# State-space scan, per-token head attention and two routed expert layers

A Trainium2 kernel in raw Bass, and a series of changes to it. Each change is traced through the code, then its result is given.

The kernel keeps 4096 tokens of 128 channels in `x_all` as 32 tiles of 128, worked in eight groups of four tiles. It normalises, runs a 16-state scan whose products the tensor engine sums in PSUM, then adds attention across heads; beside these, two expert layers each route every token to two of eight experts in 72 blocks. GPSIMD gathers token rows from `rows_dram` and scatters results to `res_dram`; the sync queue loads those results back into four pairs of slots named by `results`, where `weight` scales them and `combine` adds them to `x_all`. The second normalisation applies two layer norms in a row, with `rstd` and then `rstd2`. Order between engines comes from explicit semaphores such as `s_back`, `s_scl`, `s_x1` and `s_var`, with `Steps` counting same-engine completions.

## The inputs

The reference program's inputs, by name, type and shape:

~~~text
L0_attn_x: float32 [16, 256, 128]
L0_attn_A_log: float32 [128, 16]
L0_attn_D_param: float32 [128]
L0_attn_W_bc: float32 [128, 32]
L0_attn_W_dt: float32 [128, 64]
L0_attn_W_dtproj: float32 [64, 128]
L0_attn_b_dtproj: float32 [128]
L0_ffn_gate_w: float32 [8, 128]
L0_ffn_w1: float32 [8, 128, 512]
L0_ffn_b1: float32 [8, 512]
L0_ffn_w2: float32 [8, 512, 128]
L0_ffn_b2: float32 [8, 128]
L1_attn_W_Q: float32 [128, 128]
L1_attn_W_K: float32 [128, 128]
L1_attn_W_V: float32 [128, 128]
L1_ffn_gamma: float32 [128]
L1_ffn_beta: float32 [128]
L1_ffn_Wg: float32 [8, 128]
L1_ffn_bg: float32 [8]
L1_ffn_W1: float32 [8, 512, 128]
L1_ffn_b1: float32 [8, 512]
L1_ffn_W2: float32 [8, 128, 512]
L1_ffn_b2: float32 [8, 128]
~~~

## The kernel

This version passes the check below. Parts that the changes do not touch are left out, as marked.

~~~python
from contextlib import ExitStack
import concourse.bass as bass
from concourse import mybir
ALU = mybir.AluOpType
ACT = mybir.ActivationFunctionType
AX_X = mybir.AxisListType.X
F32, F16, BF16 = mybir.dt.float32, mybir.dt.float16, mybir.dt.bfloat16
I32, U32 = mybir.dt.int32, mybir.dt.uint32
P = 128
SEQ, SLEN, D = 16, 256, 128
NTOK = SEQ * SLEN
TILES = NTOK // P
GROUPS = 8
TG = TILES // GROUPS
GC = TG * P
NS = 16
RANK = 64
NE = 8
HID = 512
HC = HID // P
HEADS, HD = 16, 8
LN_EPS = 1e-5
TOP_EPS = (1e-9, 1e-8)
BLOCKS = 72
TICKS = ((0, 7, 10, 11, 11, 11, 11, 11), (9,) * GROUPS)
LATE = 6
WINDOW = 4
CR = 4
PR = 4
SUMLAG = 3
FETCHED = 3
BPG = 9
QKV = 2
EXPS = 7
DRAIN = 7
BACK = 4
FR = 3
DOWN = 4
XIN = 4
XR = 8
RR = 4
AHEAD = 4
PAIRS = 2 * TILES
CHUNK = 8
CHUNKS = PAIRS // CHUNK
POOL_HIGH = (1, 4, 6)
assert BLOCKS >= 2 * TILES + NE - 1 and all(sum(t) == BLOCKS for t in TICKS) and BLOCKS % XR == 0 and XR % 2 == 0 and BLOCKS % RR == 0
CLOSE = sum(TICKS[0][:-1]) + NS
class Steps:
    def __init__(self, eng, sem):
        self.eng, self.sem, self.n = eng, sem, 0
    def done(self, ins):
        ins.then_inc(self.sem, 1)
        self.n += 1
    def wait(self):
        self.eng.wait_ge(self.sem, self.n)
    def seq(self, ins):
        self.done(ins)
        self.wait()
def build(nc, a, out):
    ctx = ExitStack()
    with ctx:
        def sb(name, shape, dt=F32):
            return ctx.enter_context(nc.sbuf_tensor(name, shape, dt))
        def ps(name, shape, dt=F32):
            return ctx.enter_context(nc.psum_tensor(name, shape, dt))
        def sem(name):
            return ctx.enter_context(nc.semaphore(name))
        def dram(name, shape, dt):
            return nc.dram_tensor(name, shape, dt, kind="Internal").ap()
        rows_dram = [dram(f"rows{l}", [NTOK, 2 * D], F16) for l in range(2)]
        NRES = 2 * NTOK
# ... lines 73 to 131 left out
        s_late = sem("s_late")
        s_b1T, s_b1h, s_b1p, s_b2p = sem("s_b1T"), sem("s_b1h"), sem("s_b1p"), sem("s_b2p")
        s_w2 = sem("s_w2")
        s_stage = [sem(f"s_stage{i}") for i in range(8)]
# ... lines 136 to 138 left out
        s_low1, s_high1, s_inv, s_idx = sem("s_low1"), sem("s_high1"), sem("s_inv"), sem("s_idx")
        s_row = [sem(f"s_row{i}") for i in range(XR)]
        s_sent = [sem(f"s_sent{i}") for i in range(RR)]
        s_back = [sem(f"s_back{i}") for i in range(BACK)]
        s_out = sem("s_out")
        s_pool = sem("s_pool")
        s_act = sem("s_act")
        s_dve = sem("s_dve")
        s_const = sem("s_const")
        s_aexp = sem("s_aexp")
        s_avec = sem("s_avec")
        s_whi, s_wlo = sem("s_whi"), sem("s_wlo")
        s_var, s_rstd = sem("s_var"), sem("s_rstd")
        s_xn = sem("s_xn")
        s_xnT = sem("s_xnT")
        s_xT = sem("s_xT")
        s_lg = sem("s_lg")
        s_bc, s_parts = sem("s_bc"), sem("s_parts")
        s_low, s_lowout = sem("s_low"), sem("s_lowout")
        s_pre = sem("s_pre")
        s_abs, s_relu = sem("s_abs"), sem("s_relu")
        s_soft = sem("s_soft")
        s_delta = sem("s_delta")
        s_mask, s_rank = sem("s_mask"), sem("s_rank")
        s_expin, s_expout = sem("s_expin"), sem("s_expout")
# ... lines 164 to 212 left out
        SMALL = 22
        def group(g):
            return bass.ds(g * GC, GC)
        def tile(g, t):
            return bass.ds(g * GC + t * P, P)
        def col(i):
            return bass.ds(i, 1)
        def ticks_of(l, g):
            return range(sum(TICKS[l][:g]), sum(TICKS[l][:g + 1]))
        def inverted_at(c):
            return 3 + 2 * c
        def po_of(l, b):
            return pb[:, 3, 0:D] if l == 1 and b % 2 else po[:, 0:D]
        def turned(par):
            return ph[:, 0, :] if par else py
        def logs(g):
            return tmp_b if g % 2 else tmp_a
        def results(l, i):
            return big[:, i * GC:(i + 1) * GC] if l else decay[:, i, :]
        def highs(e, c):
            for i in range(CHUNK):
                q = c * CHUNK + i
                ins = e.tensor_scalar(high_one[:, c % 2, i, :], count_h[:, 0:BLOCKS], at_f[:, 1, q:q + 1],
                                      float(P * (q + 1)), ALU.is_equal, ALU.mult)
            return ins
        def block_at(tick, lag):
            b = tick - lag
            return b if 0 <= b < BLOCKS else None
        def c_row(at):
            return c_ring[:, at % CR - 2, :] if at % CR >= 2 else work[:, at % CR, :]
        def product_row(at):
            return work[:, 2 + at % PR, :]
# ... lines 245 to 253 left out
        def experts_of(e):
            values = {}
            def of(b):
                if b not in values:
                    values[b] = e.value_load(eid[0:1, col(b)], min_val=0, max_val=NE - 1)
                return values[b]
            return of
        @block.sync
        def _(e):
# ... lines 263 to 278 left out
            for dst, src in small:
                e.dma_start(dst, src).then_inc(s_small, 16)
            def experts(i):
                l, n = i // NE, i % NE
                if i >= 8:
                    e.wait_ge(s_wlo, i - 7)
                e.dma_start(stage[:, i % 8, 0:HID], a[f"w1_{l}"][n]).then_inc(s_stage[i % 8], 16)
            for i in range(8):
                experts(i)
            def second(l):
                for n in range(0, NE, 2):
                    at = (l * NE + n) * HID
                    e.dma_start(w2f[:, at:at + 2 * HID].rearrange("p (n h) -> p n h", n=2),
                                a[f"w2_{l}"][n:n + 2].rearrange("n p h -> p n h")).then_inc(s_w2, 16)
            second(0)
            for dst, src in ((wqkv[:, :], a["wqkv"]), (gb[:, 0, :], a["gamma"].to_broadcast([P, D])),
                             (gb[:, 1, :], a["beta"].to_broadcast([P, D]))):
                e.dma_start(dst, src).then_inc(s_late, 16)
            for l in range(2):
                for g in range(GROUPS):
# ... lines 299 to 301 left out
                    if l == 0:
                        e.wait_ge(s_cT, g + 1)
                        e.dma_start(c_dram[:, group(g)], c_stage[112:128, g % 2, :]).then_inc(s_cst[g % 2], 16)
                        experts(8 + g)
                for k in range(2):
# ... lines 307 to 323 left out
                for turn_ in range(0, GROUPS // BACK):
                    for q in range(BACK):
                        g = turn_ * BACK + q
                        e.wait_ge(s_x1, g + (1 + l * GROUPS))
                        for k in range(2):
                            e.dma_start(results(l, 2 * q + k).rearrange("p (t c) -> p t c", t=TG),
                                        res_dram[l][bass.ds(g * GC + k * NTOK, GC), :].rearrange(
                                            "(t p) c -> p t c", p=P)).then_inc(s_back[q], 16)
        @block.gpsimd
        def _(e):
# ... lines 334 to 352 left out
            for k in range(2):
                st.seq(e.affine_select(out=chosen[:, :], in_=chosen[:, :], compare_op=ALU.not_equal, fill=1.0,
                                       base=-64 * k, pattern=[[-1, 2 * NE * HC]], channel_multiplier=1))
            e.memset(eid[:, :], 0).then_inc(s_const, 1)
            e.wait_ge(s_small, 16 * SMALL)
            e.tensor_copy(b2_parts[0:2 * NE, :], b2_raw[0:2 * NE, :])
            st.seq(e.tensor_copy(b2_parts[64:64 + 2 * NE, :], b2_raw[64:64 + 2 * NE, :]))
            e.tensor_tensor(b2_parts[64:64 + 2 * NE, :], b2_raw[64:64 + 2 * NE, :], b2_parts[64:64 + 2 * NE, :],
                            ALU.subtract).then_inc(s_b2p, 1)
            e.wait_ge(s_b2p, 1)
            def rows_low(l, g):
                e.wait_ge(s_rhi, l * GROUPS + g + 1)
                hi, lo = (rows[:, g % 2, :, k * D:(k + 1) * D] for k in range(2))
                e.tensor_tensor(lo, (xf if l else xn)[:, g * TG:(g + 1) * TG, :], hi, ALU.subtract).then_inc(s_rlo, 1)
            for i in range(2 * NE):
                if i % 2 == 0:
                    rows_low(0, i // 2)
                e.wait_ge(s_whi, i + 1)
                sl = slice(i * HID, (i + 1) * HID)
                e.tensor_tensor(w1l[:, sl], stage[:, i % 8, 0:HID], w1h[:, sl], ALU.subtract).then_inc(s_wlo, 1)
            e.wait_ge(s_wlo, 2 * NE)
            e.memset(starts, 0.0).then_inc(s_zero, 1)
            for l in range(2):
# ... lines 376 to 387 left out
                def indices_in(l):
                    for k in range(2):
                        e.wait_ge(s_rout[k], 16 * (GROUPS // 2) * (l + 1))
                    e.wait_ge(s_idx, l + 1)
                def fetch(b):
                    at = l * BLOCKS + b
                    if at >= XR:
                        e.wait_ge(s_xr, (at - XR) // 2 + 1)
                    e.indirect_dma_start(xrow[:, b % XR, :], None, rows_dram[l],
                                         bass.IndirectOffsetOnAxis(row_of[:, b:b + 1], 0)).then_inc(s_row[b % XR], 16)
                def send(b):
                    e.wait_ge(s_res, l * BLOCKS + b + 1)
                    e.indirect_dma_start(res_dram[l], bass.IndirectOffsetOnAxis(pair_of[:, b:b + 1], 0),
                                         res[:, b % RR, :], None, bounds_check=NRES - 1,
                                         oob_is_err=False).then_inc(s_sent[b % RR], 16)
                def blocks_tick(tick):
                    if tick + AHEAD < BLOCKS:
                        fetch(tick + AHEAD)
                    if (b := block_at(tick, DOWN + 2)) is not None:
                        send(b)
                def weigh(at):
                    e.wait_ge(s_c[at % CR], 16 * (at // CR + 1))
                    e.wait_ge(s_scan, at + 1 + NS)
                    e.tensor_tensor(product_row(at), product_row(at), c_row(at), ALU.mult).then_inc(s_prod, 1)
                for at in range(NS, GROUPS * NS) if l == 0 else ():
                    if at == NS + FETCHED:
                        indices_in(0)
                        for b in range(AHEAD):
                            fetch(b)
                    if (tick := tick_at(at // NS, at % NS)) is not None:
                        blocks_tick(tick)
                    weigh(at)
                if l == 1:
                    indices_in(1)
                    for b in range(AHEAD):
                        fetch(b)
                for tick in range(BLOCKS + DRAIN) if l else range(CLOSE, BLOCKS + DRAIN):
                    blocks_tick(tick)
        @block.scalar
        def _(e):
            st = Steps(e, s_act)
            e.sem_inc(s_v, 1)
            e.wait_ge(s_small, 16 * SMALL)
            e.activation(avec[:, :], cols[:, 2:2 + NS], ACT.Exp).then_inc(s_aexp, 1)
            def rstd_of(n):
                e.wait_ge(s_var, n)
                e.activation(rstd[:, :], vare[:, :], ACT.Sqrt).then_inc(s_rstd, 1)
            def weight(l, g):
                q = g % BACK
                e.wait_ge(s_topw, l + 1)
                e.wait_ge(s_back[q], g // BACK * 32 + (32 + l * (32 * GROUPS // BACK)))
                for k in range(2):
                    for t in range(TG):
                        at = results(l, 2 * q + k)[:, t * D:(t + 1) * D]
                        ins = e.activation(at, at, ACT.Identity, scale=topw[:, k, col(g * TG + t)])
                    ins.then_inc(s_scl, 1)
            def gate_exp(n):
                e.wait_ge(s_expin, n)
                e.activation(logits_all, logits_all, ACT.Exp).then_inc(s_expout, 1)
            rstd_of(1)
            def channels_out(g):
                e.wait_ge(s_xnT, g + 1)
                e.copy(xT[:, group(g)], py).then_inc(s_xT, 1)
            def low_out(g):
                e.wait_ge(s_low, g + 1)
                if g > 0:
                    e.wait_ge(s_pre, g)
                e.copy(low, pb[0:RANK, 2, :]).then_inc(s_lowout, 1)
            def c_out(g):
                e.wait_ge(s_bc, g + 1)
                if g >= 2:
                    e.wait_ge(s_cst[g % 2], 16 * (g // 2))
                e.copy(c_stage[96:128, g % 2, :], pb[96:128, 1, :]).then_inc(s_cT, 1)
            def softplus(g):
                e.wait_ge(s_pre, g + 1)
# ... lines 463 to 472 left out
            def weights_high(i):
                e.wait_ge(s_stage[i % 8], 32 if i >= NE else 16)
                sl = slice(i * HID, (i + 1) * HID)
                e.copy(w1h[:, sl], stage[:, i % 8, 0:HID]).then_inc(s_whi, 1)
            def rows_high(l, g):
# ... lines 478 to 481 left out
                if g >= 2:
                    e.wait_ge(s_rout[g % 2], 16 * (g // 2 + l * GROUPS // 2))
                e.copy(rows[:, g % 2, :, 0:D], (xf if l else xn)[:, g * TG:(g + 1) * TG, :]).then_inc(s_rhi, 1)
            e.wait_ge(s_b1T, 1)
            e.copy(b1_parts[:, :], pb[:, 0, 0:P]).then_inc(s_b1h, 1)
            channels_out(0)
            for g in range(GROUPS):
# ... lines 489 to 497 left out
            def table_for(function):
                st.seq(e.activation(table[:, :], avec[0:1, 0:1], function))
            def decay_of(g, n):
                e.wait_ge(s_scan, g * NS + (n + 1))
                inner = [v.rearrange("p (s t) -> p s t", t=SLEN)[:, :, 1:SLEN] for v in (decay[:, n, :], big[:, group(g)])]
                e.activation(inner[0], inner[1], ACT.Exp, scale=avec[:, n:n + 1]).then_inc(s_a, 1)
            def block_in(l, b):
                pair = (l * BLOCKS + b) // 2
                e.wait_ge(s_xr, pair + 1)
                if pair >= 2:
                    e.wait_ge(s_l1, 2 * pair - 2)
                e.copy(xrT[:, pair % 2, :], px[:, 0:4 * D]).then_inc(s_xrout, 1)
            def block_gelu(l, b):
                at = l * BLOCKS + b
                e.wait_ge(s_l1, at + 1)
                if at >= FR:
                    e.wait_ge(s_l2, at - FR + 1)
                e.activation(hid_f[:, b % FR, :], ph[:, b % 2, :], ACT.Gelu).then_inc(s_gelu, 1)
            def block_out(l, b):
                at = l * BLOCKS + b
                e.wait_ge(s_l2, at + 1)
                e.wait_ge(s_sent[b % RR], 16 * (at // RR))
                e.copy(res[:, b % RR, :], po_of(l, b)).then_inc(s_res, 1)
# ... lines 521 to 527 left out
            def scan_group(g, due):
                for n in range(NS):
                    if (tick := tick_at(g, n)) is not None:
                        blocks_tick(0, tick)
                    if n % WINDOW == 0 and 0 < g * NS + n <= (GROUPS - 1) * NS:
                        due.extend(range(g * NS + n - WINDOW, g * NS + n))
                    if due and (tick is None or tick % 2 == 0):
                        for at in due:
                            decay_of(at // NS + 1, at % NS)
                        due.clear()
                        if g > 0:
                            table_for(ACT.Gelu)
                if g == GROUPS - 1:
                    for tick in range(CLOSE, BLOCKS + DRAIN):
                        blocks_tick(0, tick)
            e.wait_ge(s_wlo, 2 * NE)
            e.wait_ge(s_avec, 1)
            for n in range(NS):
                decay_of(0, n)
            due = []
            for g in range(GROUPS):
                scan_group(g, due)
            for g in range(GROUPS):
                weight(0, g)
            rstd_of(2)
            def normalise(g):
                for t in range(TG):
                    ins = e.activation(work_all[:, tile(g, t)], x_all[:, tile(g, t)], ACT.Identity,
                                       bias=ntmp[:, col(g * TG + t)], scale=rstd[:, col(g * TG + t)])
                ins.then_inc(s_xn, 1)
            e.wait_ge(s_norm, 1)
            normalise(0)
            normalise(1)
            e.wait_ge(s_var, 3)
            e.activation(rstd2, var2, ACT.Sqrt).then_inc(s_rstd, 1)
            for pair in range(0, GROUPS // 2 - 1):
                for par in range(2):
                    g = pair * 2 + par
                    e.wait_ge(s_xnT, g + (GROUPS + 1))
                    e.copy(xT[:, group(g)], turned(par)).then_inc(s_xT, 1)
                    normalise(g + 2)
            for g in range(GROUPS - 2, GROUPS):
                e.wait_ge(s_xnT, g + (GROUPS + 1))
                e.copy(xT[:, group(g)], turned(g % 2)).then_inc(s_xT, 1)
            for g in range(GROUPS):
                rows_high(1, g)
            gate_exp(2)
            def v_out(g):
                e.wait_ge(s_qkv, g + 2)
                if g >= 2:
                    e.wait_ge(s_tran, g)
                e.copy(v_of[g % 2].rearrange("p (t c h) -> p t c h", t=TG, c=HD),
                       pb[:, 2, :].rearrange("p (t h c) -> p t c h", t=TG, c=HD)).then_inc(s_v, 1)
            def head_exps(g):
                for k, at in enumerate((q_of[g % 2], work[:, 1, :])):
                    e.wait_ge(s_qks, g * 2 + (k + 2))
                    e.activation(at, at, ACT.Exp).then_inc(s_qke, 1)
# ... lines 585 to 599 left out
            for g in range(GROUPS + 2):
                if g < GROUPS:
                    weight(1, g)
                if g >= 2:
                    e.wait_ge(s_x1, g - 2 + (GROUPS + BACK + 1))
                    e.dma_start(out[bass.ds((g - 2) * GC, GC), :].rearrange("(t p) d -> p t d", p=P),
                                x[:, bass.ds((g - 2) * TG, TG), :]).then_inc(s_out, 16)
            e.wait_ge(s_out, 16 * GROUPS)
        @block.tensor
        def _(e):
            e.sem_inc(s_qkv, 1)
            e.wait_ge(s_const, 1)
            e.wait_ge(s_small, 16 * SMALL)
            def to_channels(src, g, dst=py):
                for t in range(TG):
                    ins = e.transpose(dst[:, t * P:(t + 1) * P], src[:, tile(g, t)], idf[:, :])
                ins.then_inc(s_xnT, 1)
            def gate_logits(l, g, src):
                for t in range(TG):
                    at = (g * TG + t) * NE
                    ins = e.matmul(po[:, at:at + NE], src[:, tile(g, t)], gate1[:, :] if l else gate[:, 0, :],
                                   start=True, stop=True)
                ins.then_inc(s_lg, 1)
            def ranks(l):
                e.wait_ge(s_mask, l + 1)
                e.matmul(pb[:, 0, 0:TILES * NE], upper[:, :], mask[:, :], start=True, stop=True)
                e.matmul(pb[:, 1, 0:TILES * NE], ones[:, :], mask[:, :], start=True, stop=True).then_inc(s_rank, 1)
            e.transpose(pb[:, 0, 0:P], b1[:, :], idf[:, :])
            e.matmul(pb[:, 0, P:P + NE], gbc[:, 1:2].to_broadcast([P, P]), gate[:, 1, :], start=True, stop=True)\
                .then_inc(s_b1T, 1)
            e.wait_ge(s_xn, 1)
            to_channels(work_all, 0)
            for g in range(GROUPS):
                e.wait_ge(s_xT, g + 1)
                if g > 0:
                    e.wait_ge(s_lowout, g)
                e.matmul(pb[0:RANK, 2, :], wdt[:, :], xT[:, group(g)], start=True, stop=True).then_inc(s_low, 1)
                if g > 0:
                    e.wait_ge(s_parts, g)
                    e.wait_ge(s_cT, g)
                e.matmul(pb[:, 1, :], wbc[:, :], xT[:, group(g)], start=True, stop=True).then_inc(s_bc, 1)
                gate_logits(0, g, xT)
                if g + 1 < GROUPS:
# ... lines 643 to 645 left out
                if g > 0:
                    e.wait_ge(s_relu, g)
                e.matmul(ph[:, 0, :], wdp[:, :], low, start=True, stop=True).then_inc(s_pre, 1)
            ranks(0)
            e.wait_ge(s_slot, 1)
            def spread(g, n, bank, ready, c):
                e.matmul(pb[:, bank, :], pick[:, c + n:c + n + 1].to_broadcast([96, P]), parts[0:96, group(g)],
                         start=True, stop=True).then_inc(ready, 1)
            def b_row(g, n):
                at = g * NS + n
                if at >= 3:
                    e.wait_ge(s_scan, NS + at - 2)
                spread(g, n, at % 3, s_bb, 0)
            def y_sum(g, n):
                e.wait_ge(s_prod, g * NS + (n + 1))
                if n == 0:
                    e.wait_ge(s_att, g + 1)
                e.matmul(py, idf[:, :], product_row(g * NS + n), start=(n == 0), stop=(n == NS - 1))\
                    .then_inc(s_ysum, 1)
# ... lines 665 to 719 left out
            def to_tokens(g):
                e.wait_ge(s_yT, g + 1)
                for t in range(TG):
                    ins = e.transpose(py[:, t * P:(t + 1) * P], yT[:, t * P:(t + 1) * P], idf[:, :])
                ins.then_inc(s_yTT, 1)
            def scan_group(g, expert):
                for n in range(NS):
                    if n + 2 < NS:
                        b_row(g, n + 2)
                    elif g + 1 < GROUPS:
                        b_row(g + 1, n + 2 - NS)
                    for c in range(CHUNKS):
                        if inverted_at(c) == g * NS + n:
                            invert(0, c)
                    if n == LATE and g == 1:
                        e.wait_ge(s_b1p, 1)
                        e.wait_ge(s_b2p, 1)
                        e.wait_ge(s_w2, 8 * NE)
                    if n < SUMLAG and g > 0:
                        y_sum(g - 1, NS - SUMLAG + n)
                    if n == SUMLAG and g > 0:
                        to_tokens(g - 1)
                    if n == SUMLAG + 1:
                        y_sum(g, 0)
                    if n > SUMLAG:
                        y_sum(g, n - SUMLAG)
                    if (tick := tick_at(g, n)) is not None:
                        blocks_tick(0, tick, expert)
                if g == GROUPS - 1:
                    for n in range(NS - SUMLAG, NS):
                        y_sum(g, n)
                    for tick in range(CLOSE, BLOCKS + DRAIN):
                        blocks_tick(0, tick, expert)
                    to_tokens(g)
# ... lines 754 to 780 left out
            def head_group(g, expert):
                for i, tick in enumerate(ticks_of(1, g)):
                    blocks_tick(1, tick, expert)
                    if i == QKV and g + 1 < GROUPS:
                        head_products(g + 1)
# ... lines 786 to 796 left out
        def _(e):
            st = Steps(e, s_dve)
            e.sem_inc(s_scan, NS)
            e.sem_inc(s_x1, BACK)
            for free in (s_delta, s_att, s_qks, s_tran):
                e.sem_inc(free, 1)
            def stats_of(src, g):
                for t in range(TG):
                    ins = e.bn_stats(stats[:, bass.ds(g * TG + t, 1), :].rearrange("p a c -> p (a c)"),
                                     src[:, tile(g, t)])
                return ins
            def moments(n):
                m_even, q_even, m_odd, q_odd = (stats[:, :, i] for i in (1, 2, 4, 5))
                e.tensor_tensor(mean[:, :], m_even, m_odd, ALU.add)
                st.seq(e.tensor_tensor(ntmp[:, :], m_even, m_odd, ALU.subtract))
                st.seq(e.tensor_tensor(ntmp[:, :], ntmp[:, :], ntmp[:, :], ALU.mult))
                st.seq(e.tensor_tensor(vare[:, :], q_even, q_odd, ALU.add))
                e.tensor_scalar(mean[:, :], mean[:, :], 0.5, None, ALU.mult)
                st.seq(e.tensor_scalar(vare[:, :], vare[:, :], 1.0 / D, LN_EPS, ALU.mult, ALU.add))
                e.scalar_tensor_tensor(out=vare[:, :], in0=ntmp[:, :], scalar=0.25, in1=vare[:, :],
                                       op0=ALU.mult, op1=ALU.add).then_inc(s_var, 1)
                e.wait_ge(s_rstd, n)
                st.seq(e.reciprocal(rstd[:, :], rstd[:, :]))
                st.seq(e.tensor_tensor(ntmp[:, :], rstd[:, :], rstd[:, :], ALU.mult))
                st.seq(e.tensor_tensor(ntmp[:, :], ntmp[:, :], vare[:, :], ALU.mult))
                st.seq(e.tensor_scalar(ntmp[:, :], ntmp[:, :], -0.5, 1.5, ALU.mult, ALU.add))
                st.seq(e.tensor_tensor(rstd[:, :], rstd[:, :], ntmp[:, :], ALU.mult))
            def normalise(dst, src, g):
                for t in range(TG):
                    ins = e.tensor_scalar(dst[:, tile(g, t)], src[:, tile(g, t)],
                                          mean[:, col(g * TG + t)],
                                          rstd[:, col(g * TG + t)], ALU.subtract, ALU.mult)
                return ins
            def lows(l, c):
                if c >= 2:
                    e.wait_ge(s_inv, l * CHUNKS + c - 1)
                for i in range(CHUNK):
                    q = c * CHUNK + i
                    e.tensor_scalar(low_one[:, c % 2, i, :], count_h[:, :], at_f[:, 0, q:q + 1], None,
                                    ALU.is_equal)
                if l == 0 or c in POOL_HIGH:
                    e.wait_ge(s_high1, POOL_HIGH.index(c) + CHUNKS + 1 if l else c + 1)
                else:
                    st.seq(highs(e, c))
# ... lines 841 to 843 left out
            def rows_at(l):
                e.wait_ge(s_inv, (l + 1) * CHUNKS)
                v = po[:, 0:BLOCKS]
                st.seq(e.tensor_scalar(empty, v, 0.0, float(NRES + P), ALU.is_equal, ALU.mult))
                st.seq(e.scalar_tensor_tensor(out=pair_of[:, :], in0=v, scalar=float(-P), in1=empty,
                                              op0=ALU.add, op1=ALU.add))
                e.tensor_scalar(row_of[:, :], pair_of[:, :], NTOK - 1, None, ALU.bitwise_and).then_inc(s_idx, 1)
            def route(l):
                full, scratch = [P, TILES, NE], [0]
                def place(n):
                    scratch[0] += n
                    return work_all[:, scratch[0] - n:scratch[0]]
                def tk(v):
                    return v.rearrange("p (t k) -> p t k", t=TILES)
# ... lines 858 to 877 left out
                e.tensor_tensor(logits[:, :, :], logits[:, :, :], top[:, :, 0:1].to_broadcast(full),
                                ALU.subtract).then_inc(s_expin, 1)
                e.wait_ge(s_rank, l + 1)
                rank, tot = tk(pb[:, 0, 0:TILES * NE]), tk(pb[:, 1, 0:TILES * NE])
# ... lines 882 to 903 left out
                hits3 = hits[0:1, :].rearrange("p (b k) -> p b k", b=BLOCKS)
                st.seq(e.tensor_tensor(hits3, count[0:1, 0:BLOCKS].unsqueeze(2).to_broadcast([1, BLOCKS, NE]),
                                       ends[0:1, :].unsqueeze(1).to_broadcast([1, BLOCKS, NE]), ALU.is_ge))
                st.seq(e.tensor_reduce(hit[0:1, :], hits3, AX_X, ALU.add))
                e.tensor_scalar(eid[:, :], hit[0:1, :], float(NE - 1), None, ALU.min).then_inc(s_slot, 1)
                for c in range(CHUNKS if l else 0):
                    lows(l, c)
                e.wait_ge(s_expout, l + 1)
                e.tensor_reduce(sums, logits[:, :, :], AX_X, ALU.add)
                st.seq(e.tensor_tensor(spare, second, logits[:, :, :], ALU.mult))
                st.seq(e.tensor_reduce(second_e, spare, AX_X, ALU.add))
                st.seq(e.scalar_tensor_tensor(out=sums, in0=sums, scalar=TOP_EPS[l], in1=second_e,
                                              op0=ALU.mult, op1=ALU.add))
                st.seq(e.tensor_scalar(sums, sums, 1.0, None, ALU.add))
                st.seq(e.reciprocal(topw[:, 0, :], sums))
                e.tensor_tensor(topw[:, 1, :], topw[:, 0, :], second_e, ALU.mult).then_inc(s_topw, 1)
                e.wait_ge(s_topw, l + 1)
            def combine(l, turn_, q):
                g = turn_ * BACK + q
                for k in range(2):
                    e.wait_ge(s_scl, (l * GROUPS + g) * 2 + k + 1)
                    ins = e.tensor_tensor(x_all[:, group(g)], x_all[:, group(g)], results(l, 2 * q + k), ALU.add)
                    if k == 0:
                        st.seq(ins)
                ins.then_inc(s_x1, 1)
                e.wait_ge(s_x1, g + (BACK + 1 + l * GROUPS))
            for i in range(XIN):
                e.wait_ge(s_x[i], 16)
                for g in range(i * GROUPS // XIN, (i + 1) * GROUPS // XIN):
                    st.done(stats_of(x_all, g))
            st.wait()
            moments(1)
            e.wait_ge(s_const, 1)
            e.tensor_copy(row_f[:, :], row_i)
            e.tensor_copy(count_h[:, :], count_i)
            st.seq(e.tensor_copy(count[:, :], count_i))
            e.wait_ge(s_aexp, 1)
            e.tensor_scalar(avec[:, :], avec[:, :], -1.0, None, ALU.mult).then_inc(s_avec, 1)
            def scan_input(g):
                e.wait_ge(s_bc, g + 1)
                pg, left = parts[0:96, group(g)], hid[0:96, 0, :]
                st.seq(e.tensor_copy(pg, pb[0:96, 1, :]))
                e.tensor_tensor(left, pb[0:96, 1, :], pg, ALU.subtract).then_inc(s_parts, 1)
                e.wait_ge(s_parts, g + 1)
                e.tensor_copy(parts[32:64, group(g)], hid[32:64, 0, :])
                st.seq(e.tensor_copy(parts[64:96, group(g)], hid[64:96, 0, :]))
                st.seq(e.tensor_tensor(hid[64:96, 0, :], hid[64:96, 0, :], parts[64:96, group(g)], ALU.subtract))
                st.seq(e.tensor_copy(parts[64:96, group(g)], hid[64:96, 0, :]))
            def above_zero(g):
                e.wait_ge(s_abs, g + 1)
                e.tensor_scalar(big[:, group(g)], ph[:, 0, :], cols[:, 0:1], 0.0, ALU.add, ALU.max).then_inc(s_relu, 1)
            def soft(g, log):
                e.wait_ge(s_soft, g + 1)
                e.wait_ge(s_relu, g + 1)
                e.tensor_tensor(big[:, group(g)], big[:, group(g)], log, ALU.add).then_inc(s_delta, 1)
                st.seq(e.engine_nop())
            AHEAD = 2
            for g in range(AHEAD):
                normalise(work_all, x_all, g).then_inc(s_xn, 1)
            e.wait_ge(s_b1h, 1)
            e.tensor_tensor(b1_parts[64:128, :], pb[64:128, 0, 0:P], b1_parts[64:128, :], ALU.subtract)
            e.tensor_tensor(bgate[:, :], bgate[:, :], pb[:, 0, P:P + NE], ALU.add)
            e.tensor_scalar(gate1[:, :], gate[:, 1, :], gbc[:, 0:1], None, ALU.mult).then_inc(s_b1p, 1)
            scan_input(0)
            above_zero(0)
            for pair in range(0, GROUPS // 2 - 1):
                g = pair * 2
                normalise(work_all, x_all, g + 2).then_inc(s_xn, 1)
                scan_input(g + 1)
                above_zero(g + 1)
                normalise(work_all, x_all, g + 3).then_inc(s_xn, 1)
                scan_input(g + 2)
                for k in range(2):
                    soft(g + k, logs(k))
                above_zero(g + 2)
# ... lines 979 to 983 left out
            e.wait_ge(s_lg, GROUPS)
            st.seq(e.tensor_copy(logits_all, po[:, 0:TILES * NE]))
            route(0)
            def block_out(l, b):
                at = l * BLOCKS + b
                e.wait_ge(s_l2, at + 1)
                if at >= RR:
                    e.wait_ge(s_sent[b % RR], 16 * (at // RR))
                e.tensor_copy(res[:, b % RR, :], po[:, 0:D]).then_inc(s_res, 1)
            def blocks_tick(l, tick):
                if (b := block_at(tick, DOWN + 1)) is not None:
                    block_out(l, b)
            dx = work[:, 6, :]
            def drive(g, n):
                at = g * NS + n
                e.wait_ge(s_bb, at + 1)
                e.tensor_tensor(pb[:, at % 3, :], dx, pb[:, at % 3, :], ALU.mult).then_inc(s_bx, 1)
            def scan(g, n):
                at = g * NS + n
# ... lines 1003 to 1008 left out
            def weigh(g, n):
                at = g * NS + n
                e.wait_ge(s_c[at % CR], 16 * (at // CR + 1))
                e.wait_ge(s_scan, g * NS + (n + 1 + NS))
                e.tensor_tensor(product_row(at), product_row(at), c_row(at), ALU.mult).then_inc(s_prod, 1)
            def begin_scan(g):
                st.seq(e.tensor_tensor(dx, big[:, group(g)], xT[:, group(g)], ALU.mult))
                drive(g, 0)
            def skip_in(g):
                e.wait_ge(s_ysum, (g + 1) * NS)
                e.scalar_tensor_tensor(out=yT, in0=xT[:, group(g)], scalar=cols[:, 1:2], in1=py,
                                       op0=ALU.mult, op1=ALU.add).then_inc(s_yT, 1)
            def end_scan(g):
                e.wait_ge(s_yTT, g + 1)
                e.tensor_tensor(x_all[:, group(g)], x_all[:, group(g)], py, ALU.add).then_inc(s_att, 1)
            def scan_group(g):
                for n in range(NS):
                    if n + 1 < NS:
                        drive(g, n + 1)
                    if (tick := tick_at(g, n)) is not None:
                        blocks_tick(0, tick)
                    scan(g, n)
                    for c in range(CHUNKS):
                        if inverted_at(c) == g * NS + n + 1:
                            lows(0, c)
                    if inverted_at(CHUNKS) == g * NS + n + 1:
                        rows_at(0)
                    if n >= 1 and g == 0:
                        weigh(g, n - 1)
                    if n == SUMLAG - 1 and g > 0:
                        skip_in(g - 1)
                    if n == SUMLAG and g > 0:
                        end_scan(g - 1)
                if g == 0:
                    weigh(g, NS - 1)
                if g + 1 < GROUPS:
                    begin_scan(g + 1)
                if g == GROUPS - 1:
                    skip_in(g)
                    for tick in range(CLOSE, BLOCKS + DRAIN):
                        blocks_tick(0, tick)
                    end_scan(g)
            e.wait_ge(s_zero, 1)
            begin_scan(0)
            for g in range(GROUPS):
                scan_group(g)
            for turn_ in range(0, GROUPS // BACK):
                for q in range(BACK):
                    combine(0, turn_, q)
                    st.done(stats_of(x_all, turn_ * BACK + q))
            st.wait()
            moments(2)
            e.scalar_tensor_tensor(out=ntmp[:, :], in0=mean[:, :], scalar=-1.0, in1=rstd[:, :],
                                   op0=ALU.mult, op1=ALU.mult).then_inc(s_norm, 1)
            st.seq(e.tensor_tensor(tmp2, rstd[:, :], rstd[:, :], ALU.mult))
            st.seq(e.scalar_tensor_tensor(out=tmp2, in0=vare[:, :], scalar=-LN_EPS, in1=tmp2,
                                          op0=ALU.add, op1=ALU.mult))
            e.tensor_scalar(var2, tmp2, LN_EPS, None, ALU.add).then_inc(s_var, 1)
            e.wait_ge(s_rstd, 3)
            st.seq(e.reciprocal(rstd2, rstd2))
            st.seq(e.tensor_tensor(tmp2, rstd2, rstd2, ALU.mult))
            st.seq(e.tensor_tensor(tmp2, tmp2, var2, ALU.mult))
            st.seq(e.tensor_scalar(tmp2, tmp2, -0.5, 1.5, ALU.mult, ALU.add))
            st.seq(e.tensor_tensor(rstd2, rstd2, tmp2, ALU.mult))
            e.wait_ge(s_late, 48)
            def scaled(g):
                e.wait_ge(s_xn, g + (GROUPS + 1))
                for t in range(TG):
                    at, i = tile(g, t), g * TG + t
                    ins = e.scalar_tensor_tensor(out=big[:, at], in0=work_all[:, at], scalar=rstd2[:, i:i + 1],
                                                 in1=gb[:, 0, :], op0=ALU.mult, op1=ALU.mult)
                ins.then_inc(s_xf, 1)
            def shifted(g):
                e.wait_ge(s_xf, g + 1)
                v = big[:, group(g)].rearrange("p (t c) -> p t c", t=TG)
                e.tensor_tensor(v, v, gb[:, 1, :].unsqueeze(1).to_broadcast([P, TG, D]), ALU.add).then_inc(s_gb, 1)
            for g in range(GROUPS):
                scaled(g)
                if g > 0:
                    shifted(g - 1)
            shifted(GROUPS - 1)
            e.wait_ge(s_lg, 2 * GROUPS)
            st.seq(e.tensor_tensor(logits[:, :, :], po[:, 0:TILES * NE].rearrange("p (t k) -> p t k", t=TILES),
                                   rstd2.unsqueeze(2).to_broadcast([P, TILES, NE]), ALU.mult))
            st.seq(e.tensor_tensor(logits[:, :, :], logits[:, :, :],
                                   bgate[:, :].unsqueeze(1).to_broadcast([P, TILES, NE]), ALU.add))
            e.wait_ge(s_add, GROUPS)
            route(1)
            rows_at(1)
            k_, t_, o_ = (work[:, i, :] for i in (1, 3, 4))
            raw = t_[:, TG * HD * HD:2 * TG * HD * HD]
            qmax, kmax, qsum, ksum = (work[:, 5, i * 64:i * 64 + n] for i, n in enumerate((64, 32, 64, 32)))
            full = [P, HEADS, HD, HD]
            last = [P, HD, HD, HEADS]
            def head_shift(g):
                psq = pb[:, 0, :].rearrange("p (c d) -> p c d", d=HD)
                psk = pb[:, 1, :].rearrange("p (t h d) -> p t d h", t=TG, d=HD)
                e.wait_ge(s_qkv, g + 2)
                e.tensor_reduce(qmax, psq, AX_X, ALU.max)
                st.seq(e.tensor_reduce(kmax.rearrange("p (t d) -> p t d", t=TG), psk, AX_X, ALU.max))
                e.tensor_tensor(q_of[g % 2].rearrange("p (c d) -> p c d", d=HD), psq,
                                qmax.unsqueeze(2).to_broadcast([P, TG * HEADS, HD]), ALU.subtract).then_inc(s_qks, 1)
                e.tensor_tensor(k_.rearrange("p (t d h) -> p t d h", t=TG, d=HD), psk,
                                kmax.rearrange("p (t d) -> p t d", t=TG).unsqueeze(3).to_broadcast(
                                    [P, TG, HD, HEADS]), ALU.subtract).then_inc(s_qks, 1)
            def head_state(g):
                e.wait_ge(s_qke, g * 2 + 2)
# ... lines 1116 to 1134 left out
            def head_out(g):
# ... lines 1136 to 1146 left out
                st.seq(e.tensor_tensor(o3, o3, qsum.unsqueeze(2).to_broadcast([P, TG * HEADS, HD]), ALU.mult))
                e.tensor_tensor(x_all[:, group(g)], x_all[:, group(g)], o_, ALU.add).then_inc(s_att, 1)
            head_shift(0)
            for g in range(GROUPS):
# ... lines 1151 to 1157 left out
def kernel(**inputs):
# ... lines 1159 to 1163 left out
    def columns(b):
        return b.reshape(NE, HC, P).transpose(2, 0, 1).reshape(P, NE * HC)
# ... lines 1166 to 1180 left out
    aps = {k: nc.dram_tensor("in_" + k, w.shape, mybir.dt.from_np(w.dtype), kind="ExternalInput").ap()
           for k, w in arrays.items()}
    out = nc.dram_tensor("out", [NTOK, D], F32, kind="ExternalOutput").ap()
# ... lines 1184 to 1187 left out
~~~

## The check

Each version is built for the chip and then run in the instruction-level simulator with its race detector on. The run must end, and the outputs must be finite and agree with the reference within bounds. A version can fail by a data race (a PSUM bank conflict among them), a semaphore race, a deadlock, NaN or inf, wrong values, a read of memory that it has not written, or a refusal by the build. The simulator fills memory that was never written with NaN and refuses most reads of bytes that still belong to an earlier tile.

## Change 1, to the kernel above

~~~diff
--- before.py
+++ after.py
@@ -436,11 +436,10 @@
                 q = g % BACK
                 e.wait_ge(s_topw, l + 1)
                 e.wait_ge(s_back[q], g // BACK * 32 + (32 + l * (32 * GROUPS // BACK)))
-                for k in range(2):
-                    for t in range(TG):
-                        at = results(l, 2 * q + k)[:, t * D:(t + 1) * D]
-                        ins = e.activation(at, at, ACT.Identity, scale=topw[:, k, col(g * TG + t)])
-                    ins.then_inc(s_scl, 1)
+                for t in range(TG):
+                    at = results(l, 2 * q + 1)[:, t * D:(t + 1) * D]
+                    ins = e.activation(at, at, ACT.Identity, scale=topw[:, 1, col(g * TG + t)])
+                ins.then_inc(s_scl, 1)
             def gate_exp(n):
                 e.wait_ge(s_expin, n)
                 e.activation(logits_all, logits_all, ACT.Exp).then_inc(s_expout, 1)
@@ -547,6 +546,8 @@
             due = []
             for g in range(GROUPS):
                 scan_group(g, due)
+            e.wait_ge(s_const, 1)
+            st.seq(e.activation(table[:, :], idf[0:1, 0:1], ACT.Sqrt))
             for g in range(GROUPS):
                 weight(0, g)
             rstd_of(2)
@@ -920,12 +921,16 @@
                 e.wait_ge(s_topw, l + 1)
             def combine(l, turn_, q):
                 g = turn_ * BACK + q
-                for k in range(2):
-                    e.wait_ge(s_scl, (l * GROUPS + g) * 2 + k + 1)
-                    ins = e.tensor_tensor(x_all[:, group(g)], x_all[:, group(g)], results(l, 2 * q + k), ALU.add)
-                    if k == 0:
-                        st.seq(ins)
-                ins.then_inc(s_x1, 1)
+                e.wait_ge(s_back[q], turn_ * 32 + (32 + l * (32 * GROUPS // BACK)))
+                for t in range(TG):
+                    at = x_all[:, tile(g, t)]
+                    ins = e.scalar_tensor_tensor(out=at, in0=results(l, 2 * q)[:, t * D:(t + 1) * D],
+                                                 scalar=topw[:, 0, col(g * TG + t)], in1=at,
+                                                 op0=ALU.mult, op1=ALU.add)
+                st.seq(ins)
+                e.wait_ge(s_scl, l * GROUPS + g + 1)
+                e.tensor_tensor(x_all[:, group(g)], x_all[:, group(g)], results(l, 2 * q + 1), ALU.add)\
+                    .then_inc(s_x1, 1)
                 e.wait_ge(s_x1, g + (BACK + 1 + l * GROUPS))
             for i in range(XIN):
                 e.wait_ge(s_x[i], 16)
@@ -1065,7 +1070,6 @@
                                           op0=ALU.add, op1=ALU.mult))
             e.tensor_scalar(var2, tmp2, LN_EPS, None, ALU.add).then_inc(s_var, 1)
             e.wait_ge(s_rstd, 3)
-            st.seq(e.reciprocal(rstd2, rstd2))
             st.seq(e.tensor_tensor(tmp2, rstd2, rstd2, ALU.mult))
             st.seq(e.tensor_tensor(tmp2, tmp2, var2, ALU.mult))
             st.seq(e.tensor_scalar(tmp2, tmp2, -0.5, 1.5, ALU.mult, ALU.add))
@@ -1089,8 +1093,6 @@
             shifted(GROUPS - 1)
             e.wait_ge(s_lg, 2 * GROUPS)
             st.seq(e.tensor_tensor(logits[:, :, :], po[:, 0:TILES * NE].rearrange("p (t k) -> p t k", t=TILES),
-                                   rstd2.unsqueeze(2).to_broadcast([P, TILES, NE]), ALU.mult))
-            st.seq(e.tensor_tensor(logits[:, :, :], logits[:, :, :],
                                    bgate[:, :].unsqueeze(1).to_broadcast([P, TILES, NE]), ALU.add))
             e.wait_ge(s_add, GROUPS)
             route(1)
~~~

The first expert result's weighting moves from `weight` into `combine`, a `Sqrt` activation on `table` is added, and the reciprocal of `rstd2` and its multiplication into the logits are dropped. Two things are to be checked: whether the `s_back` and `s_scl` waits in `combine` cover each result it reads in both layers, and whether `rstd2` and the second layer's logits keep their required scale.

The sync queue adds 16 to `s_back[q]` for each of two loads per group: 32 per turn, 64 per layer. `combine` waits for `turn_ * 32 + (32 + l * (32 * GROUPS // BACK))`, which is 32 and 64 in the first layer, 96 and 128 in the second, so both loads have landed. `weight` no longer touches `results(l, 2 * q)`; the vector engine alone weights it, with `topw` that it wrote itself. `weight` now increments `s_scl` once per group, and `l * GROUPS + g + 1` asks for exactly that count before `results(l, 2 * q + 1)` is added. A slot is reloaded only after `s_x1` from its `combine`.

`var2` is (`vare` - 1e-5) · `rstd`² + 1e-5, about v/(v + 1e-5) + 1e-5. For v of 0.1 it is 1 - 9e-5. With `var2` = 1 + d, the root seeds 1 + d/2, and the refinement multiplies by about 1 - d, giving 1 - d/2, the inverse root. The logits already carry `rstd` through `normalise`; the dropped factor differs from 1 by 4.5e-5 at that v, and by less at a larger one. The `Sqrt` on `table` writes only scratch.

Verdict: it passes the check.

Result: the version passed the check.

## Change 2, to the kernel above

~~~diff
--- before.py
+++ after.py
@@ -617,16 +617,14 @@
             def gate_logits(l, g, src):
                 for t in range(TG):
                     at = (g * TG + t) * NE
-                    ins = e.matmul(po[:, at:at + NE], src[:, tile(g, t)], gate1[:, :] if l else gate[:, 0, :],
-                                   start=True, stop=True)
+                    ins = e.matmul(po[:, at:at + NE], src[:, tile(g, t)] if l == 0 else
+                                   src[:, t * P:(t + 1) * P], gate[:, l, :], start=True, stop=True)
                 ins.then_inc(s_lg, 1)
             def ranks(l):
                 e.wait_ge(s_mask, l + 1)
                 e.matmul(pb[:, 0, 0:TILES * NE], upper[:, :], mask[:, :], start=True, stop=True)
                 e.matmul(pb[:, 1, 0:TILES * NE], ones[:, :], mask[:, :], start=True, stop=True).then_inc(s_rank, 1)
-            e.transpose(pb[:, 0, 0:P], b1[:, :], idf[:, :])
-            e.matmul(pb[:, 0, P:P + NE], gbc[:, 1:2].to_broadcast([P, P]), gate[:, 1, :], start=True, stop=True)\
-                .then_inc(s_b1T, 1)
+            e.transpose(pb[:, 0, 0:P], b1[:, :], idf[:, :]).then_inc(s_b1T, 1)
             e.wait_ge(s_xn, 1)
             to_channels(work_all, 0)
             for g in range(GROUPS):
~~~

The second layer's `gate_logits` now reads `gate[:, l, :]` and group-relative columns of `src`, and the start-up matmul into `pb[:, 0, P:P + NE]` is removed. Two things are to be checked: whether `pb[:, 0, P:P + NE]` holds defined, intended values when the vector engine adds it to `bgate`, and whether the `src` given for the second layer holds group `g` at columns starting from zero.

At start-up the tensor engine now writes bank 0 of `pb` only through `e.transpose(pb[:, 0, 0:P], b1[:, :], idf[:, :])`, columns 0 to 127. That transpose raises `s_b1T`, the scalar engine copies columns 0 to 127 and raises `s_b1h`, and the vector engine proceeds. It still runs `e.tensor_tensor(bgate[:, :], bgate[:, :], pb[:, 0, P:P + NE], ALU.add)`, reading columns 128 to 135. The removed matmul was their writer; `ranks(0)` and `spread` reach bank 0 only after `s_mask` and `s_slot`, which the vector engine raises later in `route`. The read finds PSUM this kernel has not written. The Trainium skill's page "PSUM — Partial Sum Buffer" says a kernel starts with what the previous one left, so a chip would add stale numbers.

At the second place, the scalar engine stores second-layer channels with `e.copy(xT[:, group(g)], turned(par))`, 512 columns per group. In `xT`, `src[:, t * P:(t + 1) * P]` is group 0 for every g. `gate[:, l, :]` also lacks the factor put into `gate1`. These faults act in the second layer, long after the start-up read has already failed.

Verdict: it reads memory that it has not written, or goes out of bounds.

Result: the version read memory that it had not written, or went out of bounds.

~~~text
RuntimeError: Attempt to read data for psum tensor pb (id: 1) accessed memory that's uninitialized
~~~

## Change 3, to the kernel above

~~~diff
--- before.py
+++ after.py
@@ -436,11 +436,10 @@
                 q = g % BACK
                 e.wait_ge(s_topw, l + 1)
                 e.wait_ge(s_back[q], g // BACK * 32 + (32 + l * (32 * GROUPS // BACK)))
-                for k in range(2):
-                    for t in range(TG):
-                        at = results(l, 2 * q + k)[:, t * D:(t + 1) * D]
-                        ins = e.activation(at, at, ACT.Identity, scale=topw[:, k, col(g * TG + t)])
-                    ins.then_inc(s_scl, 1)
+                for t in range(TG):
+                    at = results(l, 2 * q + 1)[:, t * D:(t + 1) * D]
+                    ins = e.activation(at, at, ACT.Identity, scale=topw[:, 1, col(g * TG + t)])
+                ins.then_inc(s_scl, 1)
             def gate_exp(n):
                 e.wait_ge(s_expin, n)
                 e.activation(logits_all, logits_all, ACT.Exp).then_inc(s_expout, 1)
@@ -547,6 +546,8 @@
             due = []
             for g in range(GROUPS):
                 scan_group(g, due)
+            e.wait_ge(s_const, 1)
+            st.seq(e.activation(table[:, :], idf[0:1, 0:1], ACT.Sqrt))
             for g in range(GROUPS):
                 weight(0, g)
             rstd_of(2)
@@ -920,9 +921,13 @@
                 e.wait_ge(s_topw, l + 1)
             def combine(l, turn_, q):
                 g = turn_ * BACK + q
+                e.wait_ge(s_back[q], turn_ * 32 + (32 + l * (32 * GROUPS // BACK)))
                 for k in range(2):
-                    e.wait_ge(s_scl, (l * GROUPS + g) * 2 + k + 1)
-                    ins = e.tensor_tensor(x_all[:, group(g)], x_all[:, group(g)], results(l, 2 * q + k), ALU.add)
+                    for t in range(TG):
+                        at = x_all[:, tile(g, t)]
+                        ins = e.scalar_tensor_tensor(out=at, in0=results(l, 2 * q + k)[:, t * D:(t + 1) * D],
+                                                     scalar=topw[:, k, col(g * TG + t)], in1=at,
+                                                     op0=ALU.mult, op1=ALU.add)
                     if k == 0:
                         st.seq(ins)
                 ins.then_inc(s_x1, 1)
@@ -961,9 +966,7 @@
             for g in range(AHEAD):
                 normalise(work_all, x_all, g).then_inc(s_xn, 1)
             e.wait_ge(s_b1h, 1)
-            e.tensor_tensor(b1_parts[64:128, :], pb[64:128, 0, 0:P], b1_parts[64:128, :], ALU.subtract)
-            e.tensor_tensor(bgate[:, :], bgate[:, :], pb[:, 0, P:P + NE], ALU.add)
-            e.tensor_scalar(gate1[:, :], gate[:, 1, :], gbc[:, 0:1], None, ALU.mult).then_inc(s_b1p, 1)
+            e.tensor_tensor(b1_parts[64:128, :], pb[64:128, 0, 0:P], b1_parts[64:128, :], ALU.subtract).then_inc(s_b1p, 1)
             scan_input(0)
             above_zero(0)
             for pair in range(0, GROUPS // 2 - 1):
~~~

`weight` keeps only the second expert result, `combine` weights both by `topw` after waiting on `s_back`, a `Sqrt` activation on `table` is added, and the `bgate` and `gate1` updates are removed. Two things are to be checked: whether `gate1` and `bgate` hold what the second layer's logits need, and whether `results(l, 2 * q + 1)` is scaled exactly once and ordered between both engines.

The diff removes the `tensor_scalar` that filled `gate1` and the `tensor_tensor` that added `pb[:, 0, P:P + NE]` to `bgate`. `gate_logits` with l = 1 still multiplies by `gate1[:, :]`, and the second layer's logits still add `bgate`. That place is at fault, but it acts late: those logits need rows normalised with `moments(2)`, which follows all eight first-layer `combine` calls. `s_b1p` is still raised, so nothing halts before then.

`weight(0, 0)` waits for `s_topw` and for `s_back[0]` at 32, then rewrites `results(0, 1)`, which is `decay[:, 1, :]`, scaled by `topw[:, 1, ...]`. `combine(0, 0, 0)` waits for the same 32. Its pass with k = 0 reads `results(0, 0)`, which `weight` no longer writes, and `st.seq(ins)` then waits only on the vector engine's own count. Its pass with k = 1 reads the first tile of `decay[:, 1, :]`. `weight` raises `s_scl` after its four activations, but `combine` no longer waits for it. The read is unordered against the activation's write, a race on `decay`; where the write lands first, the result is weighted twice.

Verdict: it fails with a data race.

Result: the version failed with a data race.

~~~text
RaceCondition: Single-core race (core 0)
READ(decay) without proper synchronization with prior op WRITE(decay) which is Activation instruction #339, but this READ is only synchronized with Activation instructions through #337.
Prior Instruction I-2994 : ACT Activation wait:S[s_back0]>=32 out=[dt.float32@decay_set+512:[[8192, 128], [1, 128]]] in=[dt.float32@decay_set+512:[[8192, 128], [1, 128]], 0, dt.float32@topw_set+32:[[64, 128], [1, 1]], 0] func=ActivationFunctionType.Identity 
[cut]
~~~
